# A change to a kernel

A Trainium2 kernel in raw Bass. Each change is traced through the code before it is run; then its result is given, and at the end why.

## The inputs

From the reference program:

~~~python
kernel_name = 'mk_xattn_ffn_d1_seqx_r4_51124d'
_drawn_inputs = setup_inputs
def setup_inputs(seed: int=0):
    np.random.seed(seed)
    _w = jnp.asarray
    def _rec_inputs():
        import jax
        import jax.numpy as jnp
        _rk = jax.random.key(seed)
        x = 7.22e-05 + 1 * jax.random.normal(jax.random.fold_in(_rk, 1), (2, 1024, 256), jnp.float32)
        _lenS = 1024 - jax.random.randint(jax.random.fold_in(_rk, 7), (2,), 0, max(1, 1024 // 4) + 1, jnp.int32)
        _lenS2 = 77 - jax.random.randint(jax.random.fold_in(_rk, 8), (2,), 0, max(1, 77 // 4) + 1, jnp.int32)
        _ctx_1024P = jax.random.normal(jax.random.fold_in(_rk, 11), (2, 16, 256), jnp.float32)
        _ctx_1024c = jax.random.dirichlet(jax.random.fold_in(_rk, 511), 0.3 * jnp.ones((16,), jnp.float32), (2, 77))
        _ctx_1024t = jnp.einsum('bsk,bkd->bsd', _ctx_1024c, _ctx_1024P)
        _ctx_1024t = _ctx_1024t * jax.lax.rsqrt(jnp.mean(jnp.square(_ctx_1024t)) + 1e-12) * 0.953939
        ctx_1024 = 4.13588e-05 + 0.999923 * (_ctx_1024t + 0.3 * jax.random.normal(jax.random.fold_in(_rk, 611), (2, 77, 256), jnp.float32))
        return (x, ctx_1024)
    x, ctx_1024 = _rec_inputs()
    def _L0_xattn_setup():
        import jax, jax.numpy as jnp
        import numpy as np
        N_HEAD = 16
        key = jax.random.key(seed)
        ks = jax.random.split(key, 5)
        b, l, d = (4, 512, 256)
        dh = d // N_HEAD
        return {'q': jax.random.normal(ks[0], (b, l, d), dtype=jnp.float32), 'kv': jax.random.normal(ks[1], (b, l, d), dtype=jnp.float32), 'Wq': jax.random.normal(ks[2], (d, d), dtype=jnp.float32) * 0.02, 'Wkv': jax.random.normal(ks[3], (2 * dh, d), dtype=jnp.float32) * 0.02, 'Wc': jax.random.normal(ks[4], (d, d), dtype=jnp.float32) * 0.02}
    _L0_xattn_all = _L0_xattn_setup()
    _L0_xattn_in = {k: v for k, v in _L0_xattn_all.items() if k in ('Wq', 'Wkv', 'Wc')}
    del _L0_xattn_all
    def _L0_ffn_setup():
        import jax, jax.numpy as jnp
        import numpy as np
        HIDDEN = 256
        INTER = 512
        NUM_EXPERTS = 8
        TOPK = 2
        STD = 0.02
        key = jax.random.key(seed)
        k1, k2, k3, k4 = jax.random.split(key, 4)
        return {'hidden_states': jax.random.normal(k1, (1, 512, HIDDEN), dtype=jnp.float32), 'w1': jax.random.normal(k2, (NUM_EXPERTS, 2 * INTER, HIDDEN), dtype=jnp.float32) * STD, 'w2': jax.random.normal(k3, (NUM_EXPERTS, HIDDEN, INTER), dtype=jnp.float32) * STD, 'router_w': jax.random.normal(k4, (NUM_EXPERTS, HIDDEN), dtype=jnp.float32) * STD}
    _L0_ffn_all = _L0_ffn_setup()
    _L0_ffn_in = {k: v for k, v in _L0_ffn_all.items() if k in ('w1', 'w2', 'router_w')}
    del _L0_ffn_all
    return {'x': x, 'ctx_1024': ctx_1024, 'L0_xattn_Wq': _L0_xattn_in['Wq'], 'L0_xattn_Wkv': _L0_xattn_in['Wkv'], 'L0_xattn_Wc': _L0_xattn_in['Wc'], 'L0_ffn_w1': _L0_ffn_in['w1'], 'L0_ffn_w2': _L0_ffn_in['w2'], 'L0_ffn_router_w': _L0_ffn_in['router_w']}
def setup_inputs(seed=0):
    import zlib
    import numpy as np
    out = dict(_drawn_inputs(seed))
    spreads = {}
    factors = {'L0_xattn_Wq': 8.0, 'L0_ffn_w1': 8.0, 'L0_ffn_w2': 8.0, 'L0_ffn_router_w': 8.0}
    for name, (base, spread) in spreads.items():
        noise = np.random.default_rng([zlib.crc32(name.encode()), seed]).standard_normal(out[name].shape)
        drawn = base * np.exp(spread * noise) if base else spread * noise
        out[name] = jnp.asarray(drawn.astype(out[name].dtype))
    for name, factor in factors.items():
        out[name] = (out[name] * factor).astype(out[name].dtype)
    return out
~~~

## The kernel

This version passes the check below. Parts that the changes do not touch are left out, as marked.

~~~python
from contextlib import ExitStack
import concourse.bass as bass
from concourse import mybir
F32 = mybir.dt.float32
F32R = mybir.dt.float32r
F16 = mybir.dt.float16
BF16 = mybir.dt.bfloat16
I32 = mybir.dt.int32
U32 = mybir.dt.uint32
ALU = mybir.AluOpType
ACT = mybir.ActivationFunctionType
AX = mybir.AxisListType
ds = bass.ds
P = 128
D = 256
DC = D // P
B = 2
S = 1024
T = B * S // P
HT = 4
QW = HT * P
NH = T // HT
NK = 77
H = 16
DH = D // H
SX = NK + 8
RW = D + 8
E = 8
FI = 512
FC = FI // P
BLK = 2 * S * B // P + E - 1
GR = 4
LAST = (BLK - 1) // GR
# ... lines 34 to 40 left out
EPS = 1e-5
assert DH ** -0.5 == SCALE and NC % LR == 0 and T * E == P
# ... lines 43 to 53 stand in the diff
def build(nc, x, ctxT, Wq, WqT, WkvT, Wc, WcT, routerT, w, out):
    rows = nc.dram_tensor("rows", [(T + 1) * P, RW], F32).ap()
    lows = nc.dram_tensor("lows", [NC, P, CW], BF16).ap()
    with ExitStack() as ctx:
        def sb(name, shape, dt=F32):
            return ctx.enter_context(nc.sbuf_tensor(name, shape, dt))
        def sem(name):
            return ctx.enter_context(nc.semaphore(name))
        ps = ctx.enter_context(nc.psum_tensor("ps", [P, 8, 512], F32))
        iota_f = sb("iota_f", [P, P])
        iota_p = sb("iota_p", [P, 1])
        iota_h = sb("iota_h", [P, P], F16)
        iota_i = sb("iota_i", [P, H], I32)
        row_i = sb("row_i", [P, H], I32)
        blk_f = sb("blk_f", [P, BLK])
        tok_f = sb("tok_f", [P, T])
        spare = sb("spare", [P, 1])
        k128 = sb("k128", [P, T])
        desc = sb("desc", [P, NK])
        half = sb("half", [P, HT])
        cum = sb("cum", [P, E, E])
        lt8 = sb("lt8", [P, E, E])
        ident = sb("ident", [P, P])
        tri = sb("tri", [P, P], BF16)
        ones = sb("ones", [P, P], BF16)
        sel = sb("sel", [P, H], F32R)
        slot4 = sb("slot4", [P, HT])
        X = sb("X", [P, T, D])
        WQT = sb("WQT", [P, DC, D])
        WC = sb("WC", [P, DC, RW])
        GT = sb("GT", [P, DC, B, SX])
        WKV = sb("WKV", [P, DC, 2 * DH])
        RT = sb("RT", [P, DC, E])
        kT = sb("kT", [P, B, NK])
        vv = sb("vv", [NK, B, DH])
        kb = sb("kb", [P, B, 2, HT, NK], F32R)
        vc = sb("vc", [NK, B, 32])
        cc = sb("cc", [NK, B])
        f0 = sb("f0", [P, 1])
        k0 = sb("k0", [P, 1])
        st = sb("st", [P, T, 6])
        mv = sb("mv", [P, T, 2])
        ve = sb("ve", [P, T])
        rs = sb("rs", [P, T])
        sd = sb("sd", [P, T])
        ng = sb("ng", [P, T])
        nm = sb("nm", [P, T])
        xn = sb("xn", [P, HT, D])
        m8 = sb("m8", [P, HT, 8])
        i8 = sb("i8", [P, HT, 8], U32)
# ... lines 104 to 110 stand in the diff
        rden = sb("rden", [P, HT, 4])
        oT = sb("oT", [P, HT, DC, P])
        g2 = sb("g2", [P, HT, E])
# ... lines 114 to 119 stand in the diff
        j8 = sb("j8", [P, HT, 8], U32)
        ef = sb("ef", [P, 2, HT])
        o12 = sb("o12", [P, 2, HT, E])
        pr = sb("pr", [P, 2, HT, E])
        cnt = sb("cnt", [P, HT, E], BF16)
        csum = sb("csum", [P, E])
        runs = sb("runs", [P, NH + 1, E], BF16)
# ... lines 127 to 130 left out
        sloti = sb("sloti", [P, 2 * HT], I32)
        bki = sb("bki", [P, 2 * HT], I32)
        rmi = sb("rmi", [P, 2 * HT], I32)
        rmf = sb("rmf", [P, 2 * HT])
        colf = sb("colf", [P, 2 * HT])
        tab = sb("tab", [P, P], F16)
        nb = sb("nb", [P, E])
        end = sb("end", [P, E])
        pickb = sb("pickb", [P, BLK], F16)
        eb = sb("eb", [P, BLK], I32)
        idx = sb("idx", [P, BLK], U32)
# ... lines 142 to 147 left out
        W1lo = sb("W1lo", [P, E * WC1, CW], BF16)
        qh, ql = qhl[:, :, 0], qhl[:, :, 1]
# ... lines 150 to 156 stand in the diff
        oh1 = oh[:].rearrange("p t n -> p (t n)")
        bval = oh1[:, 0:2 * HT * P].bitcast(F16).rearrange("p (n q) -> p n q", q=P)
        xyb = oh1[:, 0:D + FI]
        asel = WQT[:].rearrange("p c d -> p (c d)").bitcast(F16).rearrange("p (n q) -> p n q", q=P)
        ebc, ebn = (pT1[:, n * BLK * E:(n + 1) * BLK * E].rearrange("p (b e) -> p b e", e=E) for n in range(2))
        ebf, first, colb, tokp, idf = (pT1[:, 2 * BLK * E + n * BLK:2 * BLK * E + (n + 1) * BLK] for n in range(5))
        ce = pT1[:, 2 * BLK * E + 5 * BLK:2 * BLK * E + 5 * BLK + E * T].rearrange("p (e t) -> p e t", t=T)
# ... lines 164 to 166 left out
        CT = pT1[:, DC * D:DC * (D + B * NK)].rearrange("p (c n) -> p c n", c=DC)
        xg = xr
        x_hi, x_lo = kb1[:, 0:D], kb1[:, D:2 * D]
        y_hi, y_lo = mT[:], kb1[:, 2 * D:2 * D + FI]
        x_b = xyb[:, 0:D]
        y_b = xyb[:, D:D + FI]
        W2lo = X[:].rearrange("p t d -> p (t d)").bitcast(BF16).rearrange("p (n w) -> p n w", w=CW)
# ... lines 174 to 188 left out
        consts = sem("consts")
# ... lines 190 to 214 left out
        ql_ok = sem("ql_ok")
        cnt_mm = sem("cnt_mm")
        mask = sem("mask")
# ... lines 218 to 224 stand in the diff
        ex_ok = sem("ex_ok")
# ... lines 226 to 233 left out
        x2_ok = sem("x2_ok")
        g2_ok = sem("g2_ok")
        st2_ok = sem("st2_ok")
# ... lines 237 to 242 stand in the diff
        exr_ok = sem("exr_ok")
        rows_ok = sem("rows_ok")
        rows_out = sem("rows_out")
# ... lines 246 to 251 left out
        sl_ok = sem("sl_ok")
        hot_ok = sem("hot_ok")
        tab_mm = sem("tab_mm")
        tab_ok = sem("tab_ok")
        tot_mm = sem("tot_mm")
        rt_l = sem("rt_l")
        pickb_ok = sem("pickb_ok")
        idx_mm = sem("idx_mm")
# ... lines 260 to 278 left out
        def _(sp):
            for u in range(NH):
                sp.dma_start(X[:, u * HT:(u + 1) * HT, :], x[u * QW:(u + 1) * QW, :].rearrange("(t p) d -> p t d", p=P)
                             ).then_inc(x_in[u], 16)
                if u == 1:
                    sp.dma_start(WCN[:, :, 0:D], Wc.rearrange("(c p) n -> p c n", p=P)).then_inc(wc_in, 16)
                    sp.dma_start(WQT[:], WqT.rearrange("(c p) n -> p c n", p=P)).then_inc(wqt_in, 16)
            sp.dma_start(WC[:, :, 0:D], WcT.rearrange("(c p) n -> p c n", p=P)).then_inc(wc_in, 16)
            for e in range(E):
                sp.dma_start(raw[:, 2 + e * EC:2 + (e + 1) * EC, :], w[e * EC:(e + 1) * EC].rearrange("n p w -> p n w")
                             ).then_inc(raw_in[e], 16)
            sp.wait_ge(pad_ok, 1)
            sp.dma_start(rows[T * P:(T + 1) * P, :], xr[:, 0, :]).then_inc(rows_out, 16)
            sp.dma_start(out[T * P:(T + 1) * P, :], xr[:, 0, 0:D]).then_inc(rows_out, 16)
            def keep_lows(start, stop):
                for n in range(start, stop):
                    sp.wait_ge(low_ok, n + 1)
                    sp.dma_start(lows[n], low[:, n % LR, :]).then_inc(low_out[n % LR], 16)
            def keep_residual(v):
                sp.wait_ge(x2_ok, (v + 1) * HT)
                sp.dma_start(out[v * QW:(v + 1) * QW, :].rearrange("(t p) d -> p t d", p=P),
# ... lines 300 to 305 stand in the diff
                for j in range(LR):
                    sp.wait_ge(low_out[j], 16 * ((e + 1) * EC // LR))
            def inner_lows(v):
                sp.wait_ge(l2_mm, (v + 1) * STEPS)
                for e in range(2 * v, 2 * v + 2):
                    stored(e)
                    sp.dma_start(W1lo[:, e * WC1:(e + 1) * WC1, :],
                                 lows[e * EC:e * EC + WC1].rearrange("n p w -> p n w")).then_inc(low_in, 16)
            def outer_lows(v):
                sp.wait_ge(x2_out, 16 * (v + 1))
                sp.wait_ge(xn2_ok, (v + 1) * HT)
                for e in range(2 * v, 2 * v + 2):
                    stored(e)
                    sp.dma_start(W2lo[:, e * WC2:(e + 1) * WC2, :],
                                 lows[e * EC + WC1:(e + 1) * EC].rearrange("n p w -> p n w")).then_inc(low_in, 16)
            kept = 0
            for v in range(NH - 1):
                at = high_before(v + 1, SLOTS - 1)
# ... lines 324 to 330 stand in the diff
            keep_lows(kept, NC)
# ... lines 332 to 336 left out
        def _(pool):
            def iota(t, pattern, mult=0, start=0):
                pool.iota(t, pattern=pattern, base=start, channel_multiplier=mult,
                          allow_small_or_imprecise_dtypes=True).then_inc(iotas, 1)
            iota(iota_f[:], [[1, P]])
            iota(iota_p[:], [[0, 1]], 1)
            iota(iota_i[:], [[0, H]], 1)
            iota(iota_h[:], [[1, P]])
            pool.memset(half[:], -0.5).then_inc(iotas, 1)
            iota(blk_f[:], [[1, BLK]])
            iota(tok_f[:], [[P, T]], 1, 1)
            iota(k128[:], [[P, T]])
            iota(desc[:], [[-1, NK]], 0, NK)
            iota(cum[:], [[1, E], [-1, E]])
            iota(spare[:], [[0, 1]], 1, T * P + 1)
            pool.wait_ge(iotas, 11)
            for u in range(NH):
# ... lines 354 to 357 left out
                pool.tensor_tensor(nm[:, here], ng[:, here], rs[:, here], ALU.mult).then_inc(nm_ok, 1)
            def splits(start, stop):
                for n in range(start, stop):
# ... lines 361 to 363 left out
                    pool.tensor_tensor(low[:, n % LR, :], raw[:, n + 2, :], W[:, n, :].bitcast(F32), ALU.subtract
                                       ).then_inc(low_ok, 1)
            done = 0
            for v in range(NH):
                until = high_before(v + 1, SLOTS - 1)
                splits(done, until)
# ... lines 370 to 375 stand in the diff
            pool.wait_ge(x2_out, 16 * NH)
            def at_rows(b):
                return bass.IndirectOffsetOnAxis(ap=idx[:, b:b + 1], axis=0)
            for b in range(BLK + GR):
                if b >= GR:
# ... lines 381 to 384 left out
                    pool.indirect_dma_start(out=out, out_offset=at_rows(c), in_=ob[:, c % GR, :], in_offset=None,
                                            compute_op=ALU.add).then_inc(sc_out, 16)
                if b < BLK:
                    pool.indirect_dma_start(out=xg[:, b % GR, :], out_offset=None, in_=rows, in_offset=at_rows(b)
                                            ).then_inc(g_in[b % GR], 16)
            pool.wait_ge(sc_out, 16 * BLK)
        @block.scalar
        def _(act):
# ... lines 393 to 411 left out
            act.copy(vv[:], ps[0:NK, 1, 160:160 + B * DH].rearrange("p (b n) -> p b n", b=B)).then_inc(kv_out, 1)
# ... lines 413 to 431 left out
            def maxima_turned(u):
                act.wait_ge(mx_tr, u + 1)
                act.copy(mT[:], ps[:, 5, :]).then_inc(mT_ok, 1)
            def exps(u, s):
# ... lines 436 to 439 left out
                act.activation(pT[0:NK, 4 * (n % 2):4 * (n % 2) + 4, :], ps[0:NK, 0:4, :], ACT.Exp).then_inc(ex_ok, 1)
# ... lines 441 to 471 left out
            turns(3)
# ... lines 473 to 493 stand in the diff
                act.wait_ge(xh_ok, b + 1)
                act.copy(x_b, x_hi.bitcast(F32)).then_inc(xb_ok, 1)
            def result(b, j, first):
# ... lines 497 to 500 left out
                act.activation(ob[:, j, :], ps[:, 4, 0:D], ACT.Copy, scale=xg[:, j, ds(e + D, 1)]).then_inc(ob_ok, 1)
            def step(i, first, last):
                for j in range(GR if not last else BLK - i * GR):
# ... lines 504 to 506 left out
                    if not (last and b == BLK - 1):
# ... lines 508 to 518 left out
            result(BLK - 1, (BLK - 1) % GR, False)
        @block.vector
        def _(dve):
            dve.wait_ge(iotas, 5)
            dve.tensor_scalar(ident[:], iota_f[:], iota_p[:, 0:1], None, ALU.is_equal).then_inc(consts, 1)
            dve.memset(ones_f, 1.0).then_inc(consts, 1)
            dve.memset(ones[:], 1.0).then_inc(consts, 1)
            dve.tensor_scalar(tri[:], iota_f[:], iota_p[:, 0:1], None, ALU.is_gt).then_inc(consts, 1)
            dve.tensor_scalar(row_i[:], iota_i[:], 31, None, ALU.bitwise_and).then_inc(consts, 1)
            dve.tensor_scalar(iota_i[:], iota_i[:], 4, 3, ALU.logical_shift_right, ALU.bitwise_and).then_inc(consts, 1)
            dve.wait_ge(consts, 6)
            dve.tensor_tensor(sel[:], row_i[:], iota_f[:, 0:H], ALU.is_equal).then_inc(consts, 1)
            dve.tensor_tensor(slot4[:], iota_i[:, 0:HT], iota_f[:, 0:HT], ALU.is_equal).then_inc(consts, 1)
            def moments(u):
                here = slice(u * HT, (u + 1) * HT)
                dve.wait_ge(x_in[u], 16)
                for t in range(u * HT, (u + 1) * HT):
                    dve.bn_stats(st[:, t, :], X[:, t, :]).then_inc(ln_st, 1)
# ... lines 537 to 540 left out
                dve.tensor_scalar(ng[:, here], mv[:, here, 0], -1.0, None, ALU.mult).then_inc(ln_v, 1)
                dve.tensor_scalar(ve[:, here], mv[:, here, 1], EPS, None, ALU.add).then_inc(ln_v, 1)
            def picks(u):
# ... lines 544 to 546 left out
                dve.tensor_tensor(sd[:, here], ve[:, here], rs[:, here], ALU.mult).then_inc(sd_ok, 1)
                dve.wait_ge(sc_mm, u + 1)
                for i in range(HT):
                    dve.max(m8[:, i, :], sc[:, i, 0:NK]).then_inc(pick, 1)
                for i in range(HT):
                    dve.wait_ge(pick, 9 * u + i + 1)
                    dve.max_index(i8[:, i, :], m8[:, i, :], sc[:, i, 0:NK]).then_inc(pick, 1)
                dve.wait_ge(sd_ok, u + 1)
                dve.wait_ge(pick, 9 * u + 8)
                dve.tensor_tensor(x0[:, here, :], sc[:, :, NK:SX], sd[:, here].unsqueeze(2).broadcast_to([P, HT, E]),
                                  ALU.mult).then_inc(sc_used, 1)
# ... lines 558 to 571 left out
            def picked(b):
                dve.wait_ge(cnt_mm, b + 1)
                dve.tensor_copy(cc[:, b:b + 1], ps[0:NK, COUNTS[b], 400:401]).then_inc(kb_ok, 1)
                chain(dve.tensor_scalar(pk, ps[:, COUNTS[b], 320:320 + NK], 0.5, None, ALU.is_ge))
                chain(dve.tensor_tensor(k1, pk, desc[:], ALU.mult))
                chain(dve.tensor_reduce(f0[:], k1, AX.X, ALU.max))
            def replaced(b):
                dve.wait_ge(kv_out, 2)
                chain(dve.scalar_tensor_tensor(k1, k1, f0[:, 0:1], kT[:, b, :], ALU.is_equal, ALU.mult))
                chain(dve.tensor_reduce(k0[:], k1, AX.X, ALU.add))
                chain(dve.tensor_scalar(un, pk, -1.0, 1.0, ALU.mult, ALU.add))
                chain(dve.tensor_tensor(k1, pk, kT[:, b, :], ALU.mult))
                chain(dve.scalar_tensor_tensor(kp, un, k0[:, 0:1], k1, ALU.mult, ALU.add))
            def spread(b):
                dve.tensor_tensor(kb[:, b, 0], kp.unsqueeze(1).broadcast_to([P, HT, NK]),
                                  slot4[:].unsqueeze(2).broadcast_to([P, HT, NK]), ALU.mult).then_inc(kb_ok, 1)
                dve.tensor_scalar(vc[:, b, 0:DH], vv[:, b, :], cc[:, b:b + 1], None, ALU.mult).then_inc(kb_ok, 1)
                dve.tensor_copy(vc[:, b, DH:DH + 1], cc[:, b:b + 1]).then_inc(kb_ok, 1)
                dve.wait_ge(kb_ok, KB * b + 2)
                for h in range(HT):
                    dve.scalar_tensor_tensor(kb[:, b, 1, h, :], kp, slot4[:, h:h + 1], kb[:, b, 0, h, :].bitcast(F32),
                                             ALU.mult, ALU.subtract).then_inc(kb_ok, 1)
# ... lines 594 to 608 stand in the diff
                dve.wait_ge(tu_mm, n + 1)
# ... lines 610 to 614 left out
                dve.tensor_tensor(on[:].rearrange("p t (j r o w) -> p t j r o w", j=2, r=4, o=2)[:, :, j, :, o, :],
                                  uv[:, :, :, 0:DH], rden[:].unsqueeze(3).broadcast_to([P, HT, 4, DH]), ALU.mult
                                  ).then_inc(on_ok, 1)
# ... lines 618 to 623 stand in the diff
                dve.bn_stats(st2[:, i, :], X[:, q, :]).then_inc(st2_ok, 1)
                dve.wait_ge(g2_ok, q + 1)
                dve.max(v8[:, i, :], g2[:, i, :]).then_inc(top, 1)
                dve.wait_ge(st2_ok, q + 1)
                dve.bn_aggr(mv2[:, i, :], st2[:, i, :]).then_inc(mv2_ok, 1)
                dve.wait_ge(top, TOPS * v + 2 * i + 1)
                dve.max_index(j8[:, i, :], v8[:, i, :], g2[:, i, :]).then_inc(top, 1)
# ... lines 631 to 636 stand in the diff
                dve.wait_ge(top, TOPS * v + 2 * HT + 1)
                dve.tensor_tensor(o12[:].rearrange("p k t e -> p (k t) e"),
                                  iota_f[:, 0:E].unsqueeze(1).broadcast_to([P, 2 * HT, E]),
                                  ef[:].rearrange("p k t -> p (k t)").unsqueeze(2).broadcast_to([P, 2 * HT, E]),
                                  ALU.is_equal).then_inc(top, 1)
# ... lines 642 to 644 left out
                dve.tensor_tensor(cnt[:], o12[:, 0], o12[:, 1], ALU.add).then_inc(cnt_s, 1)
                dve.wait_ge(cnt_s, v + 1)
                dve.tensor_reduce(csum[:], cnt[:].rearrange("p t e -> p e t"), AX.X, ALU.add).then_inc(run_ok, 1)
                dve.wait_ge(run_ok, 2 * v + 1)
                dve.tensor_tensor(runs[:, v + 1, :], runs[:, v, :], csum[:], ALU.add).then_inc(run_ok, 1)
# ... lines 650 to 659 stand in the diff
            def weighed(v):
                wide = lambda a: a.unsqueeze(2).broadcast_to([P, HT, E])
                dve.wait_ge(exr_ok, v + 1)
                dve.tensor_reduce(sme[:], ex[:], AX.X, ALU.add).then_inc(weigh, 1)
                dve.wait_ge(weigh, 4 * v + 2)
# ... lines 665 to 670 stand in the diff
                done = [LINKS * v]
                def link(ins):
                    done[0] += 1
# ... lines 674 to 680 stand in the diff
                link(dve.tensor_reduce(slot[:], pr[:].rearrange("p k t e -> p (k t) e"), AX.X, ALU.add))
                link(dve.tensor_copy(sloti[:], slot[:]))
                link(dve.tensor_scalar(rmi[:], sloti[:], P - 1, None, ALU.bitwise_and))
                link(dve.tensor_scalar(bki[:], sloti[:], 7, None, ALU.logical_shift_right))
                if v:
                    dve.wait_ge(tab_mm, v)
# ... lines 687 to 693 stand in the diff
                    dve.tensor_scalar(asel[:, n, :], iota_h[:], rmf[:, n:n + 1], None, ALU.is_equal).then_inc(hot_ok, 1)
# ... lines 695 to 704 stand in the diff
                            WKV[:, :, 0:DH].unsqueeze(2).broadcast_to([P, DC, P // DH, DH])).then_inc(kv_rep, 1)
# ... lines 706 to 708 left out
            dve.scalar_tensor_tensor(RT[:], ps[:, 2, 0:E].unsqueeze(1).broadcast_to([P, DC, E]), -1.0 / D, RT[:],
                                     ALU.mult, ALU.add).then_inc(rt_ok, 1)
            dve.wait_ge(rt_ok, 1)
            for b in range(B):
# ... lines 713 to 725 stand in the diff
            picks(0)
            picks(1)
            q_lows(0)
            picked(0)
            replaced(0)
# ... lines 731 to 734 left out
            maxima(0, 0)
            maxima(0, 1)
            picks(3)
            maxima(0, 2)
            q_low(3, 0)
            maxima(0, 3)
# ... lines 741 to 759 stand in the diff
                    if u >= 1 and k == 7:
# ... lines 761 to 777 stand in the diff
            def link(ins):
                links[0] += 1
# ... lines 780 to 786 stand in the diff
            link(dve.tensor_reduce(end[:], cum[:], AX.X, ALU.add))
            link(dve.tensor_tensor(ebc, blk_f[:].unsqueeze(2).broadcast_to([P, BLK, E]),
                                   end[:].unsqueeze(1).broadcast_to([P, BLK, E]), ALU.is_ge))
            link(dve.tensor_reduce(ebf, ebc, AX.X, ALU.add))
            dve.tensor_scalar(eb[:], ebf, float(E - 1), None, ALU.min).then_inc(eb_ok, 1)
            link(dve.tensor_tensor(ebn, ebc, nb[:].unsqueeze(1).broadcast_to([P, BLK, E]), ALU.mult))
            link(dve.tensor_reduce(first, ebn, AX.X, ALU.add))
            link(dve.tensor_tensor(first, blk_f[:], first, ALU.subtract))
# ... lines 795 to 801 stand in the diff
                dve.wait_ge(xh_ok, b + 1)
                dve.tensor_tensor(x_lo, ps[:, 2, 0:D], x_hi.bitcast(F32), ALU.subtract).then_inc(xl_ok, 1)
            def step(i, blocks, last):
                for j in range(blocks):
                    b = i * GR + j
                    dve.wait_ge(sg_ok, b + 1)
                    dve.tensor_tensor(yb, sg, ps[:, 1, :], ALU.mult).then_inc(y_ok, 1)
# ... lines 809 to 811 left out
                    dve.tensor_tensor(y_lo, ps[:, 3, :], y_hi.bitcast(F32), ALU.subtract).then_inc(yl_ok, 1)
# ... lines 813 to 816 left out
            step(LAST, BLK - LAST * GR, True)
        @block.tensor
        def _(pe):
# ... lines 820 to 835 left out
            pe.wait_ge(consts, 8)
# ... lines 837 to 875 left out
            def counts(b):
                pe.wait_ge(oh_ok, (b + 1) * T // B)
                if b:
                    pe.wait_ge(mT_ok, 1)
                for t in range(b * T // B, (b + 1) * T // B):
                    pe.matmul(ps[:, COUNTS[b], 320:320 + NK], ones[:], oh[:, t, :], start=(t % (T // B) == 0),
                              stop=(t % (T // B) == T // B - 1))
                for t in range(b * T // B, (b + 1) * T // B):
# ... lines 884 to 889 stand in the diff
                    pe.wait_ge(kb_ok, KB * (u // 2 + 1))
# ... lines 891 to 896 stand in the diff
                        mm = pe.matmul(ps[:, 6 + r, 0:HT * NK], part[half_, u, j, t * P:(t + 1) * P],
# ... lines 898 to 904 stand in the diff
                    pe.wait_ge(kb_ok, KB + 1)
                    pe.wait_ge(mask, CHAIN + 1)
# ... lines 907 to 916 stand in the diff
                j, o = divmod(s, 2)
                if s == 0:
                    pe.wait_ge(mT_ok, u + 1)
# ... lines 920 to 924 left out
                for m, (part, hl) in enumerate(((qh, 0), (ql, 0), (qh, 1), (None, 0))):
                    for r in range(4):
                        quad = slice(r * 32, (r + 1) * 32)
                        if part is not None:
# ... lines 929 to 935 stand in the diff
                n = u * STEPS + s
# ... lines 937 to 941 left out
                for r in range(4):
                    mm = pe.matmul(ps[r * 32:(r + 1) * 32, 4, :], vc[:, u // 2, :], pT[0:NK, 4 * (n % 2) + r, :],
                                   start=True, stop=True)
                mm.then_inc(pv_mm, 1)
            def turn_sums(u, s):
                n = u * STEPS + s
                pe.wait_ge(ut_ok, n + 1)
                for i in range(HT):
                    mm = pe.transpose(ps[:, 4, i * P:(i + 1) * P], uT[:, n % 2, i * P:(i + 1) * P], ident[:])
                mm.then_inc(tu_mm, 1)
# ... lines 952 to 961 stand in the diff
                    for c in range(DC):
                        mm = pe.transpose(ps[:, 5, ((i % 2) * DC + c) * P:((i % 2) * DC + c + 1) * P],
                                          on[:, i, c * P:(c + 1) * P], ident[:])
                mm.then_inc(o_tr, 1)
            def combine(v, i):
# ... lines 967 to 970 left out
                if i:
                    pe.wait_ge(x2_ok, v * HT + i)
                    pe.wait_ge(g2_ok, v * HT + i)
# ... lines 974 to 976 left out
            def ranks(v):
# ... lines 978 to 1004 stand in the diff
                turn_x(u, 0)
# ... lines 1006 to 1027 left out
            logits(0, 0)
            score(3, (0, 1))
            logits(0, 1)
            score(3, (2, 3))
            logits(0, 2)
            project(3, 0)
            logits(0, 3)
# ... lines 1035 to 1047 stand in the diff
                        turn_heads(u - 1, k - 1)
                    if u < NH and k % 2 == 0 and k:
# ... lines 1050 to 1074 stand in the diff
            pe.wait_ge(idx_ok, 1)
            def turn_rows(j, value):
                pe.wait_ge(g_in[j], value)
                for c in range(DC):
                    mm = pe.transpose(ps[:, 2, c * P:(c + 1) * P], xg[:, j, c * P:(c + 1) * P], ident[:])
# ... lines 1080 to 1138 left out
            pe.wait_ge(ob_ok, BLK - 1)
# ... lines 1140 to 1167 left out
~~~

## The check

Each version is built for the chip and then run in the instruction-level simulator with its race detector on. The run must end, and the outputs must be finite and agree with the reference within bounds. A version can fail by a data race, a semaphore race, a deadlock, NaN or inf, wrong values, a read of memory that it has not written, or a refusal by the build. The simulator fills memory that was never written with NaN and refuses most reads of bytes that still belong to an earlier tile. The race detector takes semaphore waits and drains, with what follows from them, as order. Queue order serves between TensorE's matmuls and transposes, except in the row-tile case below; on another engine it does not order a compute instruction's write after an earlier compute instruction's read, whatever the distance. It also counts as data races, when nothing orders them, two engines on one PSUM bank and 32-partition quadrant, reads included; two matmuls from different row tiles of one tiling mode into one bank and quadrant; and two Pool instructions in which different Q7 cores both read or both write the same 16 partitions, the cores being counted from each operand's start partition. A wait on an engine's compute instruction covers its earlier compute instructions. Most reads of SBUF or PSUM bytes last written under another tensor's name are refused, padding included.

## Change 1, to the kernel above

~~~diff
--- before.py
+++ after.py
@@ -43,11 +43,15 @@
 STEPS = 4
 SLOTS = 2 * STEPS
 COUNTS = (6, 5)
+LEAD = 2
 KB = 8
 CHAIN = 8
 HIGH_HEAD = (0, 0, 2, 0)
-HIGH_SLOT = (2, 1, 2, 1, 2, 1, 2, 1)
+HIGH_SLOT = (2, 2, 2, 1, 2, 1, 1, 1)
 HIGH_FIRST = sum(HIGH_HEAD)
+def ahead(u, k):
+    w, n = divmod(SLOTS * (u + 1) + k + LEAD, SLOTS)
+    return (w, n) if w < NH else None
 def high_before(u, k):
     n = HIGH_FIRST + u * sum(HIGH_SLOT) + sum(HIGH_SLOT[:k])
     return min(NC, n)
@@ -104,7 +108,7 @@
         i8f = sb("i8f", [P, HT])
         oh = sb("oh", [P, T, NK], BF16)
         x0 = sb("x0", [P, T, E])
-        mx = sb("mx", [P, HT, P])
+        mx = sb("mx", [P, HT, 2, H])
         mT = sb("mT", [P, QW], F32R)
         pT = sb("pT", [P, 8, QW])
         uT = sb("uT", [P, 2, QW])
@@ -114,6 +118,7 @@
         st2 = sb("st2", [P, HT, 6])
         mv2 = sb("mv2", [P, HT, 2])
         rs2 = sb("rs2", [P, HT])
+        nm2 = sb("nm2", [P, HT])
         xr = sb("xr", [P, HT, RW])
         xn2 = xr[:, :, 0:D]
         v8 = sb("v8", [P, HT, 8])
@@ -150,7 +155,7 @@
         pT1 = pT[:].rearrange("p n q -> p (n q)")
         xT = pT1[:, 2 * QW:2 * QW + 2 * DC * QW].rearrange("p (a c q) -> p a c q", a=2, c=DC)
         on = xn
-        ones_f = mx[:, 0, :]
+        ones_f = mx[:].rearrange("p t a h -> p (t a h)")
         WKR = oT[:, 0]
         oT1 = oT[:].rearrange("p t c q -> p (t c q)")
         pk, un, kp, k1 = (oT1[:, DC * P + n * NK:DC * P + (n + 1) * NK] for n in range(4))
@@ -218,7 +223,6 @@
         kb_ok = sem("kb_ok")
         l1_mm = sem("l1_mm")
         mx_ok = sem("mx_ok")
-        mx_rep = sem("mx_rep")
         mx_tr = sem("mx_tr")
         mT_ok = sem("mT_ok")
         l2_mm = sem("l2_mm")
@@ -237,6 +241,8 @@
         mv2_ok = sem("mv2_ok")
         v2_ok = sem("v2_ok")
         rs2_ok = sem("rs2_ok")
+        ng2_ok = sem("ng2_ok")
+        nm2_ok = sem("nm2_ok")
         xn2_ok = sem("xn2_ok")
         weigh = sem("weigh")
         lm_ok = sem("lm_ok")
@@ -300,6 +306,7 @@
                              X[:, v * HT:(v + 1) * HT, :]).then_inc(x2_out, 16)
             def keep_rows(v):
                 sp.wait_ge(rows_ok, v + 1)
+                sp.wait_ge(xn2_ok, (v + 1) * HT)
                 sp.dma_start(rows[v * QW:(v + 1) * QW, :].rearrange("(t p) d -> p t d", p=P), xr[:]
                              ).then_inc(rows_out, 16)
             def stored(e):
@@ -324,7 +331,7 @@
                 keep_lows(kept, at)
                 keep_residual(v)
                 inner_lows(v)
-                kept = high_before(v + 2, 2)
+                kept = high_before(v + 2, SLOTS - 1)
                 keep_lows(at, kept)
                 keep_rows(v)
                 outer_lows(v)
@@ -370,6 +377,10 @@
                 done = until
                 pool.wait_ge(v2_ok, v + 1)
                 pool.tensor_tensor(rs2[:], rs2[:], half[:], ALU.pow).then_inc(rs2_ok, 1)
+                pool.tensor_scalar(nm2[:], mv2[:, :, 0], -1.0, None, ALU.mult).then_inc(ng2_ok, 1)
+                pool.wait_ge(rs2_ok, v + 1)
+                pool.wait_ge(ng2_ok, v + 1)
+                pool.tensor_tensor(nm2[:], nm2[:], rs2[:], ALU.mult).then_inc(nm2_ok, 1)
             splits(done, NC)
             pool.wait_ge(idx_ok, 1)
             pool.wait_ge(rows_out, 16 * (NH + 2))
@@ -473,21 +484,31 @@
             high(HIGH_HEAD[3])
             q_highs(3)
             maxima_turned(0)
+            def x2_normal(v, tiles):
+                act.wait_ge(nm2_ok, v + 1)
+                act.wait_ge(rows_out, 32 + 16 * v)
+                for i in tiles:
+                    act.activation(xn2[:, i, :], X[:, v * HT + i, :], ACT.Identity, bias=nm2[:, i:i + 1],
+                                   scale=rs2[:, i:i + 1]).then_inc(xn2_ok, 1)
             for u in range(NH + 1):
                 for k in range(SLOTS):
                     if u < NH and k % 2 == 0:
                         exps(u, k // 2)
+                    if u + 1 < NH and k == 7:
+                        maxima_turned(u + 1)
                     if u < NH and k % 2 == 1:
                         sums_out(u, k // 2)
                     if u >= 1 and k in (1, 2):
                         heads_turned(u - 1, k - 1)
-                    if u >= 2 and k == 1:
+                    if u >= 2 and k == 3:
                         weights(u - 2)
+                        x2_normal(u - 2, (0, 1))
+                    if u >= 2 and k == 5:
+                        x2_normal(u - 2, (2, 3))
                     if u < NH:
                         high(HIGH_SLOT[k])
-                if u + 1 < NH:
-                    maxima_turned(u + 1)
             weights(NH - 1)
+            x2_normal(NH - 1, range(HT))
             def rows_in(b):
                 act.wait_ge(gx_tr, b + 1)
                 act.copy(x_hi, ps[:, 2, 0:D]).then_inc(xh_ok, 1)
@@ -594,15 +615,11 @@
             def maxima(u, k):
                 t, j = divmod(k, 2)
                 dve.wait_ge(l1_mm, u * SLOTS + k + 1)
-                if u and k == 0:
-                    dve.wait_ge(mx_tr, u)
-                dve.tensor_reduce(mx[:, t, j * 8:j * 8 + 8].rearrange("p (r h) -> p r h", r=2),
+                if u >= 2 and k == 0:
+                    dve.wait_ge(mx_tr, u - 1)
+                dve.tensor_reduce(mx[:, t, u % 2, j * 8:j * 8 + 8].rearrange("p (r h) -> p r h", r=2),
                                   ps[:, 6:8, 0:HT * NK].rearrange("p r (h n) -> p r h n", n=NK),
                                   AX.X, ALU.max, negate=True).then_inc(mx_ok, 1)
-                if k == SLOTS - 1:
-                    dve.wait_ge(mx_ok, (u + 1) * SLOTS)
-                    dve.tensor_copy(mx[:].rearrange("p t (r h) -> p t r h", r=4)[:, :, 1:4, 0:H],
-                                    mx[:, :, 0:H].unsqueeze(2).broadcast_to([P, HT, 3, H])).then_inc(mx_rep, 1)
             def normalise(u, s):
                 n = u * STEPS + s
                 j, o = divmod(s, 2)
@@ -618,6 +635,8 @@
             def residual(v, i):
                 q = v * HT + i
                 dve.wait_ge(wc_mm, q + 1)
+                if v and i == 0:
+                    dve.wait_ge(nm2_ok, v)
                 dve.tensor_tensor(X[:, q, :], X[:, q, :], ps[:, 5, 0:D], ALU.add).then_inc(x2_ok, 1)
                 dve.tensor_tensor(g2[:, i, :], ps[:, 5, D:RW], x0[:, q, :], ALU.add).then_inc(g2_ok, 1)
                 dve.wait_ge(x2_ok, q + 1)
@@ -631,6 +650,8 @@
             TOPS = 2 * HT + 2
             def choose(v):
                 dve.wait_ge(mv2_ok, (v + 1) * HT)
+                if v:
+                    dve.wait_ge(xn2_ok, v * HT)
                 dve.tensor_scalar(rs2[:], mv2[:, :, 1], EPS, None, ALU.add).then_inc(v2_ok, 1)
                 dve.wait_ge(top, TOPS * v + 2 * HT)
                 dve.tensor_copy(ef[:], j8[:, :, 0:2].rearrange("p t k -> p k t")).then_inc(top, 1)
@@ -650,10 +671,6 @@
             def scaled(v):
                 wide = lambda a: a.unsqueeze(2).broadcast_to([P, HT, E])
                 dve.wait_ge(rs2_ok, v + 1)
-                dve.wait_ge(rows_out, 32 + 16 * v)
-                for i in range(HT):
-                    dve.tensor_scalar(xn2[:, i, :], X[:, v * HT + i, :],
-                                      mv2[:, i, 0:1], rs2[:, i:i + 1], ALU.subtract, ALU.mult).then_inc(xn2_ok, 1)
                 dve.tensor_tensor(lm[:], g2[:], v8[:, :, 0:1].broadcast_to([P, HT, E]), ALU.subtract).then_inc(weigh, 1)
                 dve.wait_ge(weigh, 4 * v + 1)
                 dve.tensor_tensor(lm[:], lm[:], wide(rs2[:]), ALU.mult).then_inc(lm_ok, 1)
@@ -665,6 +682,7 @@
                 dve.reciprocal(sme[:], sme[:]).then_inc(weigh, 1)
                 dve.tensor_tensor(ex[:], ex[:], cnt[:], ALU.mult).then_inc(weigh, 1)
                 dve.wait_ge(weigh, 4 * v + 4)
+                dve.wait_ge(rows_out, 32 + 16 * v)
                 dve.tensor_tensor(xr[:, :, D:RW], ex[:], wide(sme[:]), ALU.mult).then_inc(rows_ok, 1)
             LINKS = 6
             def places(v):
@@ -674,7 +692,7 @@
                     ins.then_inc(rt_l, 1)
                     dve.wait_ge(rt_l, done[0])
                 dve.wait_ge(pre_mm, v + 1)
-                rank = ps[:, 5, 320:320 + HT * E].rearrange("p (t e) -> p t e", e=E)
+                rank = ps[:, 6, 320:320 + HT * E].rearrange("p (t e) -> p t e", e=E)
                 for k in range(2):
                     dve.tensor_tensor(pr[:, k], o12[:, k], rank, ALU.mult).then_inc(sl_ok, 1)
                 dve.wait_ge(sl_ok, 2 * v + 2)
@@ -687,7 +705,8 @@
                 link(dve.tensor_copy(rmf[:], rmi[:]))
                 link(dve.scalar_tensor_tensor(colf[:], ef[:].rearrange("p k t -> p (k t)"), float(T), bki[:],
                                               ALU.mult, ALU.add))
-                for n in range(2 * HT):
+            def hots(v, start, stop):
+                for n in range(start, stop):
                     i = n % HT
                     dve.tensor_scalar(bval[:, n, :], iota_h[:], colf[:, n:n + 1], tok_f[:, v * HT + i:v * HT + i + 1],
                                       ALU.is_equal, ALU.mult).then_inc(hot_ok, 1)
@@ -695,10 +714,10 @@
             def table(v):
                 dve.wait_ge(tab_mm, v + 1)
                 if v == 0:
-                    dve.tensor_copy(tab[:], ps[:, 5, 320:320 + P]).then_inc(tab_ok, 1)
+                    dve.tensor_copy(tab[:], ps[:, 7, 320:320 + P]).then_inc(tab_ok, 1)
                 else:
                     dve.wait_ge(tab_ok, v)
-                    dve.tensor_tensor(tab[:], ps[:, 5, 320:320 + P], tab[:], ALU.add).then_inc(tab_ok, 1)
+                    dve.tensor_tensor(tab[:], ps[:, 7, 320:320 + P], tab[:], ALU.add).then_inc(tab_ok, 1)
             moments(0)
             dve.wait_ge(kv_in, 16)
             dve.tensor_copy(WKR.rearrange("p c (s w) -> p c s w", w=DH),
@@ -713,13 +732,12 @@
                 dve.tensor_copy(GT[:, :, b, NK:SX], RT[:]).then_inc(gx_ok, 1)
             moments(2)
             moments(3)
-            dve.memset(mx[:], 0.0).then_inc(consts, 1)
             dve.memset(vc[:], 0.0).then_inc(consts, 1)
             dve.memset(runs[:], 0.0).then_inc(consts, 1)
             dve.wait_ge(iotas, 11)
             dve.tensor_scalar(lt8[:], cum[:], 0.0, None, ALU.is_ge).then_inc(consts, 1)
             dve.memset(xr[:], 0.0).then_inc(pad_ok, 1)
-            dve.wait_ge(consts, 12)
+            dve.wait_ge(consts, 11)
             def q_lows(u):
                 q_low(u, 0)
                 q_low(u, 1)
@@ -741,19 +759,21 @@
             q_low(3, 1)
             for k in range(4, SLOTS):
                 maxima(0, k)
+            for k in range(LEAD):
+                maxima(1, k)
             for u in range(NH + 1):
                 for k in range(SLOTS):
-                    if u + 1 < NH:
-                        maxima(u + 1, k)
+                    if ahead(u, k):
+                        maxima(*ahead(u, k))
                     if u >= 1 and k == 0:
                         normalise(u - 1, STEPS - 1)
                     if u < NH and k % 2 == 0 and k:
                         normalise(u, k // 2 - 1)
+                    if u == 0 and k == 2:
+                        picked(1)
                     if u == 0 and k == 3:
-                        picked(1)
+                        replaced(1)
                     if u == 0 and k == 4:
-                        replaced(1)
-                    if u == 0 and k == 5:
                         spread(1)
                     if u >= 1 and 3 <= k <= 6:
                         residual(u - 1, k - 3)
@@ -761,17 +781,22 @@
                         choose(u - 1)
                     if u >= 2:
                         v = u - 2
-                        if k == 0:
+                        if k == 1:
                             places(v)
-                        if k == 1:
+                        if k == 2:
                             scaled(v)
-                        if k == 2:
+                            hots(v, 0, 2)
+                        if k == 3:
+                            hots(v, 2, 4)
+                        if k == 5:
                             weighed(v)
+                            hots(v, 4, 8)
                         if k == 7:
                             table(v)
             v = NH - 1
             places(v)
             scaled(v)
+            hots(v, 0, 8)
             table(v)
             weighed(v)
             links = [LINKS * NH]
@@ -780,7 +805,7 @@
                 ins.then_inc(rt_l, 1)
                 dve.wait_ge(rt_l, links[0])
             dve.wait_ge(tot_mm, 1)
-            link(dve.tensor_tensor(ce, ps[:, 6, 360:360 + E].unsqueeze(2).broadcast_to([P, E, T]),
+            link(dve.tensor_tensor(ce, ps[:, 5, 360:360 + E].unsqueeze(2).broadcast_to([P, E, T]),
                                    k128[:].unsqueeze(1).broadcast_to([P, E, T]), ALU.is_gt))
             link(dve.tensor_reduce(nb[:], ce, AX.X, ALU.add))
             link(dve.tensor_tensor(cum[:], lt8[:], nb[:].unsqueeze(1).broadcast_to([P, E, E]), ALU.mult))
@@ -795,7 +820,7 @@
             link(dve.scalar_tensor_tensor(colb, ebf, float(T), first, ALU.mult, ALU.add))
             dve.tensor_scalar(pickb[:], colb, iota_p[:, 0:1], None, ALU.is_equal).then_inc(pickb_ok, 1)
             dve.wait_ge(idx_mm, 1)
-            link(dve.tensor_copy(tokp, ps[:, 7, 400:400 + BLK]))
+            link(dve.tensor_copy(tokp, ps[:, 4, 400:400 + BLK]))
             link(dve.tensor_scalar(idf, tokp, 0.0, spare[:, 0:1], ALU.is_equal, ALU.mult))
             dve.scalar_tensor_tensor(idx[:], tokp, -1.0, idf, ALU.add, ALU.add).then_inc(idx_ok, 1)
             def rows_low(b):
@@ -884,6 +909,7 @@
                     mm = pe.matmul(ps[0:NK, COUNTS[b], 400:401], oh[:, t, :], ones[:, 0:1], start=(t % (T // B) == 0),
                                    stop=(t % (T // B) == T // B - 1))
                 mm.then_inc(cnt_mm, 1)
+            ranked, placed = [0], [0]
             def logits(u, k):
                 t, j = divmod(k, 2)
                 if u % 2 == 0 and k == 0:
@@ -891,6 +917,10 @@
                 pe.wait_ge(ql_ok, 2 * u + j + 1)
                 if u or k:
                     pe.wait_ge(mx_ok, u * SLOTS + k)
+                if ranked[0]:
+                    pe.wait_ge(sl_ok, 2 * ranked[0])
+                if placed[0]:
+                    pe.wait_ge(tab_ok, placed[0])
                 for n, (part, hl) in enumerate(((qh, 0), (ql, 0), (qh, 1))):
                     for r in range(2):
                         half_ = slice(r * 64, (r + 1) * 64)
@@ -898,7 +928,7 @@
                                        kb[half_, u // 2, hl].rearrange("p h n -> p (h n)"), start=(n == 0), stop=(n == 2))
                 mm.then_inc(l1_mm, 1)
             def turn_maxima(u):
-                pe.wait_ge(mx_rep, u + 1)
+                pe.wait_ge(mx_ok, SLOTS * (u + 1))
                 if u == 0:
                     pe.wait_ge(ql_ok, 2 * NH)
                 if u == 1:
@@ -907,10 +937,9 @@
                 if u >= 2:
                     pe.wait_ge(g2_ok, (u - 1) * HT)
                     pe.wait_ge(x2_ok, (u - 1) * HT)
-                if u >= 3:
-                    pe.wait_ge(tab_ok, u - 2)
                 for i in range(HT):
-                    mm = pe.transpose(ps[:, 5, i * P:(i + 1) * P], mx[:, i, :], ident[:])
+                    for g in range(4):
+                        mm = pe.matmul(ps[g * 32:g * 32 + H, 5, i * P:(i + 1) * P], mx[:, i, u % 2, :], ident[:], start=True, stop=True)
                 mm.then_inc(mx_tr, 1)
             def scores_turned(u, s):
                 n = u * STEPS + s
@@ -929,7 +958,7 @@
                             keys, rhs = kb[quad, u // 2, hl, (2 * r + o) % 4, :], part[quad, u, j, :]
                         else:
                             h = j * 8 + 2 * r + o
-                            keys, rhs = sel[quad, h:h + 1].broadcast_to([32, NK]), mT[quad, :]
+                            keys, rhs = sel[r * 32:r * 32 + H, h:h + 1].broadcast_to([H, NK]), mT[r * 32:r * 32 + H, :]
                         mm = pe.matmul(ps[0:NK, r, :], keys, rhs, start=(m == 0), stop=(m == 3))
                 mm.then_inc(l2_mm, 1)
             def sums(u, s):
@@ -952,10 +981,11 @@
             def turn_heads(v, g):
                 pe.wait_ge(on_ok, (v + 1) * STEPS)
                 if g == 0:
-                    if v:
-                        pe.wait_ge(sl_ok, 2 * v)
+                    if v + 1 < NH:
+                        pe.wait_ge(mT_ok, v + 2)
                     else:
-                        pe.wait_ge(mT_ok, 2)
+                        pe.wait_ge(x2_ok, v * HT)
+                        pe.wait_ge(g2_ok, v * HT)
                 else:
                     pe.wait_ge(oT_ok, 2 * v + 1)
                 for i in range(2 * g, 2 * g + 2):
@@ -978,27 +1008,30 @@
                 pe.wait_ge(cnt_s, v + 1)
                 if v:
                     pe.wait_ge(run_ok, 2 * v)
-                if v + 2 < NH:
-                    pe.wait_ge(mT_ok, v + 3)
+                if ahead(v + 2, 0):
+                    w, n = ahead(v + 2, 0)
+                    pe.wait_ge(mx_ok, SLOTS * w + n + 1)
                 else:
-                    pe.wait_ge(tab_ok, v)
-                pe.matmul(ps[:, 5, 320:320 + HT * E], tri[:], cnt[:].rearrange("p t e -> p (t e)"), start=True, stop=False)
-                pe.matmul(ps[:, 5, 320:320 + HT * E].rearrange("p (t e) -> p t e", e=E), ones[:],
+                    pe.wait_ge(mx_ok, SLOTS * NH)
+                pe.matmul(ps[:, 6, 320:320 + HT * E], tri[:], cnt[:].rearrange("p t e -> p (t e)"), start=True, stop=False)
+                pe.matmul(ps[:, 6, 320:320 + HT * E].rearrange("p (t e) -> p t e", e=E), ones[:],
                           runs[:, v, :].unsqueeze(1).broadcast_to([P, HT, E]), start=False, stop=False)
                 for i in range(HT - 1):
-                    mm = pe.matmul(ps[:, 5, 320 + (i + 1) * E:320 + HT * E].rearrange("p (t e) -> p t e", e=E), ones[:],
+                    mm = pe.matmul(ps[:, 6, 320 + (i + 1) * E:320 + HT * E].rearrange("p (t e) -> p t e", e=E), ones[:],
                                    cnt[:, i, :].unsqueeze(1).broadcast_to([P, HT - 1 - i, E]),
                                    start=False, stop=(i == HT - 2))
                 mm.then_inc(pre_mm, 1)
             def place(v):
                 pe.wait_ge(hot_ok, 4 * HT * (v + 1))
-                if v + 1 < NH:
-                    pe.wait_ge(x2_ok, (v + 2) * HT)
-                    pe.wait_ge(g2_ok, (v + 2) * HT)
+                if ahead(v + 2, SLOTS - 2):
+                    w, n = ahead(v + 2, SLOTS - 2)
+                    pe.wait_ge(mx_ok, SLOTS * w + n + 1)
                 else:
-                    pe.wait_ge(sl_ok, 2 * NH)
+                    pe.wait_ge(mx_ok, SLOTS * NH)
+                if v:
+                    pe.wait_ge(tab_ok, v)
                 for n in range(2 * HT):
-                    mm = pe.matmul(ps[:, 5, 320:320 + P], bval[:, n, :], asel[:, n, :], start=(n == 0),
+                    mm = pe.matmul(ps[:, 7, 320:320 + P], bval[:, n, :], asel[:, n, :], start=(n == 0),
                                    stop=(n == 2 * HT - 1))
                 mm.then_inc(tab_mm, 1)
             def turns(u):
@@ -1035,13 +1068,25 @@
             project(3, 1)
             for k in range(4, SLOTS):
                 logits(0, k)
+            logits(1, 0)
             turn_maxima(0)
+            logits(1, 1)
             for u in range(NH + 1):
                 for k in range(SLOTS):
+                    if u + 1 < NH and k == 7:
+                        turn_maxima(u + 1)
                     if u < NH and k % 2 == 0:
                         scores_turned(u, k // 2)
-                    if u + 1 < NH:
-                        logits(u + 1, k)
+                    if u >= 2 and k == 1:
+                        ranks(u - 2)
+                    if u >= 2 and k == 7:
+                        place(u - 2)
+                    if ahead(u, k):
+                        logits(*ahead(u, k))
+                    if u >= 2 and k == 1:
+                        ranked[0] = u - 1
+                    if u >= 2 and k == 7:
+                        placed[0] = u - 1
                     if u < NH and k % 2 == 1:
                         sums(u, k // 2)
                     if u >= 1 and k in (1, 2):
@@ -1050,25 +1095,20 @@
                         turn_sums(u, k // 2 - 1)
                     if u >= 1 and k == 0:
                         turn_sums(u - 1, STEPS - 1)
-                    if u == 0 and k == 2:
+                    if u == 0 and k == 1:
                         counts(1)
                     if u >= 1 and 3 <= k <= 6:
                         combine(u - 1, k - 3)
-                    if u >= 2 and k == 0:
-                        ranks(u - 2)
-                    if u >= 2 and k == 7:
-                        place(u - 2)
-                if u + 1 < NH:
-                    turn_maxima(u + 1)
             v = NH - 1
             ranks(v)
             pe.wait_ge(run_ok, 2 * NH)
-            pe.wait_ge(mx_ok, SLOTS * NH)
-            pe.matmul(ps[:, 6, 360:360 + E], ones[:], runs[:, NH, :], start=True, stop=True).then_inc(tot_mm, 1)
+            pe.wait_ge(x2_ok, T)
+            pe.wait_ge(g2_ok, T)
+            pe.matmul(ps[:, 5, 360:360 + E], ones[:], runs[:, NH, :], start=True, stop=True).then_inc(tot_mm, 1)
             place(v)
             pe.wait_ge(tab_ok, NH)
             pe.wait_ge(pickb_ok, 1)
-            pe.matmul(ps[:, 7, 400:400 + BLK], tab[:], pickb[:], start=True, stop=True).then_inc(idx_mm, 1)
+            pe.matmul(ps[:, 4, 400:400 + BLK], tab[:], pickb[:], start=True, stop=True).then_inc(idx_mm, 1)
             pe.wait_ge(hi_ok, NC)
             pe.wait_ge(low_in, 16 * 2 * E)
             pe.wait_ge(eb_ok, 1)
~~~

### Trace

1. Hunks in diff order.
- `LEAD`, `ahead`, and `HIGH_SLOT` (the sum stays 12).
- `mx` becomes [P,4,2,16], with `ones_f` a view of all of it.
- `nm2`, `ng2_ok` and `nm2_ok` are new; `mx_rep` is gone.
- SP: `keep_rows` also waits `xn2_ok`; `kept` is now `high_before(v + 2, 7)`.
- Pool computes `nm2`.
- ACT: `x2_normal` writes `xn2`; `maxima_turned(u+1)` moves to k=7.
- DVE: `maxima` is parity-buffered with no replication; `residual` and `choose` gain waits; `scaled` loses the normalisation; `hots` is split out. Rank moves to bank 6, table to 7, totals to 5, idx to 4.
- PE: `logits` gains waits; `turn_maxima` becomes 16 matmuls of M=16; `scores_turned` uses K=16 for maxima; `turn_heads`, `ranks` and `place` get new waits, `ranks` and `place` also new places.

2. Sizes and constants. T=16, NH=4, HT=4. `mx` holds 4*2*16=128 elements, so `ones_f` is still [P,128]. `consts` reaches 8, then vc, runs and lt8 make 11, matching `wait_ge(consts, 11)`. The removed memset only zeroed columns that the old 128-wide transpose read; the new one reads 16 columns that `maxima` writes in full.

3. Is bank 5 fully written when `act.copy(mT[:], ps[:, 5, :])` runs? The new matmuls write partitions g*32..g*32+15 only. Rows 16-31 of each quadrant keep older data, since `start=True` clears bits, not data, as the Trainium skill's PSUM page says. At u=0, `turn_maxima` waits `ql_ok` 2*NH before writing bank 5, so bank 5 holds a q projection that `q_low` reads. A projection is [128,512] by the `part[half_, u, j, ...]` shape. Its writing line is left out, so this rests on that wait. The stale rows go into mT but are never used: `mT[r * 32:r * 32 + H, :]` reads 16 rows only.

4. Is the K=16 product right? `sel[p,h]` is 1 where p&31 == h, and h<16, so rows 16-31 of a quadrant contributed nothing before. Matmul g puts head h at row 32g+h, as replication did. Row tile r still writes only bank r. Outputs at start partition 32g are legal column tiles, and `sums` uses the same starts.

5. `maxima` lead. DVE and PE both handle (1,0) and (1,1) before the loop; `ahead(0,0)`=(1,2), `ahead(0,6)`=(2,0), `ahead(2,5)`=(3,7), and `ahead(2,6)` is None. `logits(2,0)` needs `kb_ok` 16. `spread(1)` is at DVE (0,4), `picked(1)` at (0,2) needs `counts(1)` at PE (0,1), and that needs `mT_ok` 1 from before the loop. No cycle. Buffer reuse: `maxima(2,0)` waits `mx_tr` 1 and `maxima(3,0)` waits `mx_tr` 2, the reader of the same parity each time.

6. mT overwritten early? `maxima_turned(u+1)` waits `mx_tr` u+2, and that transpose follows `scores_turned(u,3)` (k=6) on PE, whose matmuls complete in order. Closed by that wait. `turn_maxima(1)` waits `kb_ok` 9 and `mask` 9 for the counts in bank 5; `turn_maxima(2)` waits `x2_ok` and `g2_ok` 4, reached at DVE (1,6). `turn_heads(v,0)` waits `mT_ok` v+2, given at ACT (v,7); v=3 waits `x2_ok` and `g2_ok` 12 instead.

7. Rank in bank 6. `ranks(0)` at PE (2,1) waits `mx_ok` 8*3+2+1=27, given by `maxima(3,2)` at DVE (2,0). `logits(3,3)` follows at once without a wait on `sl_ok`: does it collide with the DVE read of rank? `places(0)` stands after `maxima(3,3)` on DVE, which waited `l1_mm` for that very logits. The next, `logits(3,4)`, waits `sl_ok` 2. `ranks(1)` to `ranks(3)` wait `mx_ok` 32. `ranks(2)` has no `sl_ok` wait, but `cnt_s` 3 comes from `choose(2)` at DVE (3,7), after `places(1)` at (3,1). `ranks(3)` is covered the same way.

8. Table in bank 7. `place(0)` at PE (2,7) waits `hot_ok` 16 (2+2+4 pairs at k=2,3,5) and `mx_ok` 32. All logits are issued by PE (2,5), so `placed` never matters. Later places wait `tab_ok` v. bval and asel reuse: `places(v)` waits `tab_mm` v before `hots`. Totals in bank 5 wait `x2_ok` and `g2_ok` 16. idx in bank 4 waits `tab_ok` 4, which DVE gives after its last `normalise`, itself after `sums_out`.

9. `nm2` on Pool. `v2_ok` follows `mv2_ok` on DVE, so mv2 is ready. Pool waits `rs2_ok` and `ng2_ok` before the product. Is mv2 overwritten by `residual(v,0)`? Closed by `nm2_ok` v. rs2 and nm2 overwritten while ACT reads? `choose(v)` waits `xn2_ok` 4v before writing rs2 and giving `v2_ok`; Pool then rewrites nm2. The DVE read of rs2 for `lm` is covered through `exr_ok` in `weighed`, at k=5, before k=7.

10. xr. ACT writes columns 0:D after `rows_out` 32+16v, DVE writes D:RW after the same wait. `keep_rows` waits both `rows_ok` and `xn2_ok`, so no later DMA can meet an earlier wait. W2lo over X: `outer_lows` waits `xn2_ok`, now given by ACT, the reader. The arithmetic x*rs - mean*rs is the same normalisation, with [P,1] scale and bias.

11. Deadlock through SP. Taking NC=48 as an estimate (its line is left out): `high_before(2,7)`=37, `high_before(3,7)`=49 capped. `keep_rows(0)` needs lows to 37, highs of ACT up to (2,6); its waiters are `x2_normal(1)` at ACT (3,3) and `weighed(1)` at DVE (3,5), both later. `keep_rows(1)` needs highs of slots before (3,7); its waiters are ACT (4,3) and DVE (4,5). Both are later whatever NC is. Pool's iteration v-1, which gives `nm2_ok` v, needs highs before slot (v,7) and `choose(v-1)` at DVE (v,7). `residual(v,0)` waits for it only at (v+1,3).

12. Other cross waits. ACT (2,3) `weights(0)` needs `lm_ok` from DVE (2,2), which needs `rs2_ok` 1. `weighed(0)` at DVE (2,5) needs ACT (2,3). `choose(1)` at DVE (2,7) needs ACT (2,5). Tail: DVE `choose(3)` needs `xn2_ok` 12 from ACT (4,5), then Pool, then `x2_normal(3)` with `rows_out` 80 from `keep_rows(2)`. All point backwards. `LINKS` is still 6.

13. Weighing. No fault found. The riskiest access is the whole-bank copy into mT over rows the matmuls no longer write. The printed `ql_ok` wait implies earlier full contents, and the 16-row slices keep them out of the scores. The next riskiest, the rank read beside `logits(3,3)`, is closed by `dve.wait_ge(l1_mm, ...)`. The forecast is a pass.

Verdict before the run: it passes the check (chance of passing: 84 in 100).

### Result

The version passed the check. It also gave the right result on a Trainium2 chip.

## Why change 1 passed

A near version failed with a data race:

~~~text
RaceCondition: Single-core race (core 0)
WRITE(mx) without proper synchronization with prior op READ(mx) which is PE instruction #167, but this WRITE is only synchronized with PE instructions through #166.
Prior Instruction I-2580 :  PE Matmult wait:S[ql_ok]>=8 out=[dt.float32@ps_set+2560:[[4096, 128], [1, 128]]] in=[dt.float32@ident_set:[[128, 128], [1, 128]], dt.float32@mx_set:[[512, 128], [1, 128]]] start_tensor_calc=True stop_tensor_calc=True is_transpose=True tile_size=(128, 128) tile_position=(0, 0) 
[cut]
~~~

From that version to this one (the hunks that bear on the fault; 12 others are left out):

~~~diff
--- before.py
+++ after.py
@@ -109,5 +109,5 @@
         oh = sb("oh", [P, T, NK], BF16)
         x0 = sb("x0", [P, T, E])
-        mx = sb("mx", [P, HT, P])
+        mx = sb("mx", [P, HT, 2, H])
         mT = sb("mT", [P, QW], F32R)
         pT = sb("pT", [P, 8, QW])
@@ -619,12 +618,7 @@
                 if u >= 2 and k == 0:
                     dve.wait_ge(mx_tr, u - 1)
-                col = u % 2 * H
-                dve.tensor_reduce(mx[:, t, col + j * 8:col + j * 8 + 8].rearrange("p (r h) -> p r h", r=2),
+                dve.tensor_reduce(mx[:, t, u % 2, j * 8:j * 8 + 8].rearrange("p (r h) -> p r h", r=2),
                                   ps[:, 6:8, 0:HT * NK].rearrange("p r (h n) -> p r h n", n=NK),
                                   AX.X, ALU.max, negate=True).then_inc(mx_ok, 1)
-                if k == SLOTS - 1:
-                    dve.wait_ge(mx_ok, (u + 1) * SLOTS)
-                    dve.tensor_copy(mx[:].rearrange("p t (r h) -> p t r h", r=4)[:, :, 1:4, col:col + H],
-                                    mx[:, :, col:col + H].unsqueeze(2).broadcast_to([P, HT, 3, H])).then_inc(mx_rep, 1)
             def normalise(u, s):
                 n = u * STEPS + s
@@ -936,5 +929,5 @@
                 mm.then_inc(l1_mm, 1)
             def turn_maxima(u):
-                pe.wait_ge(mx_rep, u + 1)
+                pe.wait_ge(mx_ok, SLOTS * (u + 1))
                 if u == 0:
                     pe.wait_ge(ql_ok, 2 * NH)
@@ -946,5 +939,6 @@
                     pe.wait_ge(x2_ok, (u - 1) * HT)
                 for i in range(HT):
-                    mm = pe.transpose(ps[:, 5, i * P:(i + 1) * P], mx[:, i, :], ident[:])
+                    for g in range(4):
+                        mm = pe.matmul(ps[g * 32:g * 32 + H, 5, i * P:(i + 1) * P], mx[:, i, u % 2, :], ident[:], start=True, stop=True)
                 mm.then_inc(mx_tr, 1)
             def scores_turned(u, s):
~~~

The tightest place is `mx`. `logits(1, 0)` is issued before `turn_maxima(0)`, and `maxima(1, 0)` waits only for `l1_mm` 9, because its `mx_tr` wait starts at `u >= 2`. That write can therefore run while the PE still reads `mx` for unit 0. What keeps it right is disjoint bytes: the matmul reads `mx[:, i, u % 2, :]` (parity 0) and the reduce writes `mx[:, t, u % 2, ...]` (parity 1). Same-parity reuse waits for `mx_tr` `u - 1`.

The near version had the same wait, but its transpose read `mx[:, i, :]`, all 128 columns, with unit 1's columns 16 to 31 among them. Its message names a read of 128 `mx` columns, waiting `ql_ok` 8, output at 2560 (bank 5): the first transpose of `turn_maxima(0)`, PE #167. The write is covered through #166 only. It is not named; likely it is `maxima(1, 0)`, with #166 the last matmul of `logits(1, 0)`.

The deciding rule comes from the message and the code: a write needs a wait that covers another engine's earlier read of the same bytes, even where those values are not used. In the kernel before the change, `turn_maxima(0)` preceded all of `logits(1, k)`, so the `l1_mm` wait covered it, and `mx_tr` was also waited for at `u and k == 0`.

The trace in hindsight. The forecast was right. Steps 2 and 5 decide it: the new matmul "reads 16 columns", and the buffer is reused by parity. Step 5 closes only units 2 and 3; it never sets `maxima(1, 0)` beside `turn_maxima(0)`, where no semaphore orders the pair and only the parity index separates them. Step 13 ranks other accesses as riskiest. 

Step 3 rests on the left-out projection lines, step 11 on an estimated NC, and steps 9 and 12 on the left-out body of `weights`. The pass settles for this run that the stale rows of bank 5 do no harm and that the SP order does not deadlock; the chip result agrees on the values.

To carry over. When work is issued further ahead into a double-buffered tensor, check that each reader's access pattern covers only its own half; a full-width read also touches the half being written, and a wait that skips the first units does not order the two.
